# A change to a kernel

A Trainium2 kernel in raw Bass. Each change is traced through the code before it is run; then its result is given, and at the end why.

## The inputs

From the reference program:

~~~python
kernel_name = 'mk_macaron_d1_jaxref_r8_4f13b4'
~~~

The reference program's inputs, by name, type and shape:

~~~text
L0_attn_x: float32 [4, 1024, 128]
L0_attn_Wq: float32 [128, 128]
L0_attn_Wk: float32 [128, 128]
L0_attn_Wv: float32 [128, 128]
L0_attn_Wo: float32 [128, 128]
L0_attn_gamma: float32 [128]
L0_attn_beta: float32 [128]
L0_attn_Wg1: float32 [128, 8]
L0_attn_Wg2: float32 [8, 128]
L0_ffn_Wr: float32 [8, 128]
L0_ffn_br: float32 [8]
L0_ffn_W1: float32 [8, 512, 128]
L0_ffn_b1: float32 [8, 512]
L0_ffn_W2: float32 [8, 128, 512]
L0_ffn_b2: float32 [8, 128]
~~~

## The kernel

This version passes the check below. Parts that the changes do not touch are left out, as marked.

~~~python
from collections import namedtuple
from contextlib import ExitStack
import numpy as np
import concourse.bass as bass
from concourse import mybir
F32 = mybir.dt.float32
BF16 = mybir.dt.bfloat16
I32 = mybir.dt.int32
ALU = mybir.AluOpType
ACT = mybir.ActivationFunctionType
AX_X = mybir.AxisListType.X
P = 128
BATCH, SEQ, D = 4, 1024, 128
STEPS = SEQ // P
TOKEN_TILES = BATCH * STEPS
EXPERTS, FF = 8, 512
FB = FF // P
SPLIT = ((3, 5), (4, 4))
LAYERS, GROUPS = len(SPLIT), 2
# ... lines 20 to 31 left out
UNIT = list_units()
LAYER_TILES = UNIT[GROUPS].start
MAX_TILES = max(u.tiles for u in UNIT)
MAX_SLOTS = max(u.slots for u in UNIT)
# ... lines 36 to 44 stand in the diff
RING = 24
W1_BUFS = 4
LOAD_SEMS = 8
SCATTER_SEMS = 12
ROUND = 1.5 * 2.0 ** 23
RSQRT_MAGIC = float(0x5F3759DF + 0x00800000)
# ... lines 51 to 57 stand in the diff
    CONST[_name] = (_at, _width)
    _at += _width
CONST_W = _at
Step = namedtuple("Step", "n par")
BIAS_W = FF + D
def step(k):
    return Step(k, k % 2)
def wait(eng, sem, value):
    if value > 0:
        eng.wait_ge(sem, value)
class Chain:
    def __init__(self, eng, sem):
        self.eng, self.sem, self.k = eng, sem, 0
# ... lines 71 to 74 left out
def build(nc, x, w1t, bias, w2t, wrt, br, wqkv, wg1t, wg2, wo, gamma, beta, decay, const, out):
    with ExitStack() as ctx:
        def sb(name, shape, dt=F32):
            return ctx.enter_context(nc.sbuf_tensor(name, shape, dt))
        def pb(name, shape=(P, 512)):
            return ctx.enter_context(nc.psum_tensor(name, list(shape), F32))
        def sem(name):
            return ctx.enter_context(nc.semaphore(name))
# ... lines 83 to 99 left out
        decay_sb = sb("decay_sb", [P, HEADS * P])
# ... lines 101 to 103 left out
        wqkv_sb = sb("wqkv_sb", [P, 3 * D])
        wo_sb = sb("wo_sb", [P, D])
        wg_sb = sb("wg_sb", [P, D])
        gb_sb = sb("gb_sb", [P, 2])
        upper_bf = sb("upper_bf", [P, P], BF16)
        ones_bf = sb("ones_bf", [P, P], BF16)
# ... lines 110 to 123 stand in the diff
        o_gT = sb("o_gT", [P, BATCH * P])
        wg1_sb, wg2_sb = o_gT[0:HD, 0:D], o_gT[0:HD, D:2 * D]
        carry = sb("carry", [P, BATCH * D])
# ... lines 127 to 145 left out
        AHEAD, OUTPUT, ROUTED = 0, BATCH, 2 * BATCH
        LN_W = max(3 * BATCH, MAX_TILES)
        st = sb("st", [P, LN_W, 6])
        mean2, var, yy, tt, uu = (sb(n, [P, LN_W]) for n in ("mean2", "var", "yy", "tt", "uu"))
        rstd = [sb(f"rstd{i}", [P, LN_W]) for i in range(2)]
        shift = [sb(f"shift{i}", [P, LN_W]) for i in range(2)]
        bank = [pb(f"bank{i}") for i in range(8)]
        def cst(name, rows_=P):
            a, w = CONST[name]
            return const_sb[0:rows_, a:a + w]
        ident = cst("ident")
        per_batch = lambda ap, w=D: ap.rearrange("p (b d) -> p b d", b=BATCH)
        rows_v = rows[:, :].rearrange("p (t w) -> p t w", w=ROW)
        row_of = lambda t: rows[:, t * ROW:(t + 1) * ROW]
        x_of = lambda t: rows[:, t * ROW:t * ROW + D]
        n_of = lambda t: normed[:, t * D:(t + 1) * D]
        x_of_step = lambda s: rows_v[:, s * BATCH:(s + 1) * BATCH, 0:D]
        in_ring = lambda G, lo=0, hi=ROW: ring[:, G % RING * ROW + lo:G % RING * ROW + hi]
        ids_in_ring = lambda G: in_ring(G, ID_AT, ID_AT + 1).bitcast(I32)
        x_loaded = [sem(f"x_loaded{c}") for c in range(STEPS)]
        const_loaded, decay_loaded = sem("const_loaded"), sem("decay_loaded")
# ... lines 167 to 172 left out
        rnT_ready, rnT_copied, rows_kept = sem("rnT_ready"), sem("rnT_copied"), sem("rows_kept")
        logits_ready, logits_added = sem("logits_ready"), sem("logits_added")
        logits_added0 = [sem(f"logits_added0_{g}") for g in range(GROUPS)]
        ln_chain0 = [sem(f"ln_chain0_{g}") for g in range(GROUPS)]
# ... lines 177 to 180 left out
        slot_loaded = [sem(f"slot_loaded{r}") for r in range(LOAD_SEMS)]
        scattered = [sem(f"scattered{r}") for r in range(SCATTER_SEMS)]
        w1_loaded = [sem(f"w1_loaded{r}") for r in range(W1_BUFS)]
        xT_ready, xT_copied, b1_copied, slot_normed = sem("xT_ready"), sem("xT_copied"), sem("b1_copied"), sem("slot_normed")
        up_a, up_b, relu_a, relu_b = sem("up_a"), sem("up_b"), sem("relu_a"), sem("relu_b")
# ... lines 186 to 202 stand in the diff
        EARLY_SCATTERS = 6
        ROUTE_TURN = SPLIT[1][0] - 1 + 3
        xT_bank, bank_a, bank_b, y_bank = bank[0], bank[1], bank[2], bank[6]
        counts_bank = bank[5]
        router_bank = [bank[4], bank[7]]
        SMALL = 11
        wait_scattered = lambda eng, G: eng.wait_ge(scattered[G % SCATTER_SEMS], 16 * (G // SCATTER_SEMS + 1))
# ... lines 210 to 224 stand in the diff
            by_step = lambda ap: ap.rearrange("(b c p) d -> p c b d", b=BATCH, p=P)
            x_v, x1_v = by_step(x), by_step(x1)
            for c in range(STEPS):
                sp.dma_start(x_of_step(c), x_v[:, c]).then_inc(x_loaded[c], 16)
            def fill_slots(u):
                sp.dma_start(slots_in[u].rearrange("(p t) w -> p t w", p=P),
                             fill[:, :].unsqueeze(1).to_broadcast([P, UNIT[u].slots, ROW])).then_inc(slots_filled[u], 16)
# ... lines 232 to 283 left out
            for G in range(LAYERS * LAYER_TILES - SCATTER_SEMS, LAYERS * LAYER_TILES):
                wait_scattered(sp, G)
        @block.gpsimd
        def _(pool):
            pool.memset(fill[:, 0:ID_AT], 0.0).then_inc(fill_ready, 1)
            pool.memset(fill[:, ID_AT + 1:ROW], 0.0).then_inc(fill_ready, 1)
# ... lines 290 to 295 stand in the diff
                wait(pool, paused, k - 1)
                pool.memset(scratch[k % 2][:, :], 0.0).then_inc(paused, 1)
                pauses[0] += 1
            def sort_rows(u):
                unit = UNIT[u]
                pool.wait_ge(rows_kept, unit.layer * STEPS + (unit.first + unit.tiles) // BATCH)
# ... lines 302 to 311 left out
            def scatter(first, end):
                for G in range(first, end):
                    pool.wait_ge(y_done, G + 1)
                    if G >= SCATTER_SEMS:
                        wait_scattered(pool, G - SCATTER_SEMS)
                    pause()
                    pool.indirect_dma_start(
# ... lines 319 to 330 stand in the diff
                                   cst("carry_mask").unsqueeze(1).to_broadcast([P, BATCH, D]),
                                   ALU.mult).then_inc(delta_masked, 1)
# ... lines 333 to 355 stand in the diff
            scatter(LAYER_TILES + EARLY_SCATTERS, LAYERS * LAYER_TILES)
        @block.scalar
        def _(act):
# ... lines 359 to 362 left out
            nc.scalar.activation(gateT[0][:, 0:1], cst("decay_c"), ACT.Silu).then_inc(table_loaded, 1)
            def normalise(dst, src, par, col, done):
                for b in range(BATCH):
                    nc.scalar.activation(dst[:, b * D:(b + 1) * D], src(b), ACT.Identity,
                                         bias=shift[par][:, col + b:col + b + 1],
                                         scale=rstd[par][:, col + b:col + b + 1]).then_inc(done, 1)
# ... lines 369 to 372 left out
            def expert_pass(l, between):
# ... lines 374 to 385 left out
                def relu_first(G):
                    act.wait_ge(up_a, G + 1)
                    act.wait_ge(b1_copied, G + 1)
                    wait(act, down_done, G - 1)
                    for f in range(2):
                        last = nc.scalar.activation(hT_a[G % 2][:, f * P:(f + 1) * P], bank_a[:, f * P:(f + 1) * P], ACT.Relu,
                                                    bias=b1_cur[G % 2][:, f:f + 1])
                    last.then_inc(relu_a, 1)
                for G in range(base - 1, end):
                    if G - base in between:
                        between[G - base]()
                    if G + 1 < end:
                        copy_b1(G + 1)
# ... lines 399 to 420 stand in the diff
                nc.scalar.activation(gateT[s.par][:, :], bank[6][:, :], ACT.Tanh, scale=0.5).then_inc(gate_done, 1)
            def normalise_output(k):
                act.wait_ge(ln_ready, ln_turn(k) + 1)
                wait(act, onT_ready, k - 1)
                normalise(o_n, lambda b: o_all[:, b * D:(b + 1) * D], k % 2, OUTPUT, on_done)
# ... lines 426 to 432 stand in the diff
                for b in range(BATCH):
                    t, col = (k - 2) * BATCH + b, ROUTED + b
                    last = nc.scalar.activation(n_of(t), x_of(t), ACT.Identity,
                                                bias=shift[k % 2][:, col:col + 1], scale=rstd[k % 2][:, col:col + 1])
                tiles, cols = slice((k - 2) * BATCH, (k - 1) * BATCH), slice(ROUTED, ROUTED + BATCH)
                nc.scalar.activation(rows_v[:, tiles, SCALE_AT], rstd[k % 2][:, cols], ACT.Copy)
                nc.scalar.activation(rows_v[:, tiles, SHIFT_AT], shift[k % 2][:, cols], ACT.Copy).then_inc(rows_kept, 1)
# ... lines 440 to 472 stand in the diff
                    last = nc.scalar.activation(n_of(t), x_of(t), ACT.Identity, bias=shift[1][:, col:col + 1],
                                                scale=rstd[1][:, col:col + 1])
                last.then_inc(rows_kept, 1)
            act.wait_ge(table_loaded, 1)
            for r in range(SPLIT[0][0]):
                route_copy(r, r % 2, bank[r % 2])
            act.wait_ge(ln_chain0[1], SMALL + 2)
# ... lines 480 to 487 left out
            nc.scalar.activation(b1_t[:, :].rearrange("p (e f) -> p f e", f=FB),
                                 bank[7][:, D:D + EXPERTS * FB].rearrange("p (f e) -> p f e", f=FB),
                                 ACT.Copy).then_inc(wg_copied, 1)
            act.wait_ge(wg_copied, 1)
            expert_pass(0, {45: lambda: first_ahead(0)})
            first_ahead(1)
# ... lines 494 to 499 stand in the diff
                6: lambda: route_copy(STEPS + 6, 0, bank[4]), 9: lambda: normalise_routed(9),
                11: lambda: route_copy(STEPS + 7, 1, bank[4])})
        @block.vector
        def _(dve):
            def tile_stats(col, src, tiles=BATCH):
                for b in range(tiles):
                    last = nc.vector.bn_stats(st[:, col + b, :], src(b))
                return last
# ... lines 508 to 627 left out
            def expert_pass(l, between):
# ... lines 629 to 640 left out
                def relu_second(G):
# ... lines 642 to 644 left out
                    for f in range(2):
                        last = nc.vector.tensor_scalar(hT_b[G % 2][:, f * P:(f + 1) * P], bank_b[:, f * P:(f + 1) * P],
                                                       b1_cur[G % 2][:, 2 + f:3 + f], 0.0, ALU.add, ALU.max)
                    last.then_inc(relu_b, 1)
                def add_y(G):
                    dve.wait_ge(down_done, G + 1)
                    dve.wait_ge(biased, G + 1)
                    nc.vector.scalar_tensor_tensor(out=in_ring(G, 0, D), in0=y_bank[:, 0:D], scalar=0.5, in1=in_ring(G, 0, D),
                                                   op0=ALU.mult, op1=ALU.add).then_inc(y_done, 1)
                normalise_slot(base)
                for G in range(base - 1, end + 1):
# ... lines 656 to 659 left out
                    if G + 1 < end:
                        add_b2(G + 1)
                    if base <= G < end:
# ... lines 663 to 697 stand in the diff
                wait(dve, wo_ready, s.n)
                nc.vector.scalar_tensor_tensor(out=o_gT[:, :], in0=gateT[s.par][:, :], scalar=1.0, in1=o_nT[:, :],
                                               op0=ALU.add, op1=ALU.mult).then_inc(gated, 1)
            def residual(s):
                dve.wait_ge(wo_ready, s.n + 1)
                nc.vector.scalar_tensor_tensor(out=x_of_step(s.n), in0=per_batch(bank[7][:, :]), scalar=0.5, in1=x_of_step(s.n),
                                               op0=ALU.mult, op1=ALU.add).then_inc(res_done, 1)
            res_tile = lambda s: lambda b: x_of(s * BATCH + b)
            def first_stats():
                for c in range(2):
                    dve.wait_ge(x_loaded[c], 32)
                    last = tile_stats(c * BATCH, res_tile(c))
                last.then_inc(ln_chain, 1)
            def turn_small(k, first, end, lo, hi):
                for i in range(first, end):
                    small(i, lo, hi, k % 2, ln_chain, ln_turn(k) * (SMALL + 1), ln_ready)
            def output_stats(k):
                dve.wait_ge(o_done, k)
                return tile_stats(OUTPUT, lambda b: o_all[:, b * D:(b + 1) * D])
            def residual_stats(k):
                residual(step(k - 2))
                dve.wait_ge(res_done, k - 1)
                tile_stats(ROUTED, res_tile(k - 2)).then_inc(ln_chain, 1)
# ... lines 721 to 764 stand in the diff
            nc.vector.tensor_copy(ones_bf[:, :], cst("ones")).then_inc(bf_ready, 1)
            nc.vector.tensor_copy(rows_v[:, :, ID_AT].bitcast(I32), cst("token")).then_inc(ids_ready, 1)
            dve.wait_ge(router_loaded, 32)
# ... lines 768 to 774 left out
            dve.wait_ge(b2_loaded, 16)
            nc.vector.tensor_scalar(b2_sb[:, :], b2_sb[:, :], 0.5, None, ALU.mult).then_inc(b2_halved, 1)
# ... lines 777 to 782 stand in the diff
                    route(2)
            both = (OUTPUT, ROUTED + BATCH)
            expert_pass(1, {
                0: lambda: (output_stats(8), residual_stats(8), turn_small(8, 0, SMALL + 1, *both)),
                2: lambda: router_bias(5), 4: lambda: gate(step(7)), 5: lambda: residual_stats(9),
# ... lines 788 to 792 left out
        def _(pe):
            mm = nc.tensor.matmul
# ... lines 795 to 802 left out
            def transpose4(dst, src, done):
                for b in range(BATCH):
                    last = nc.tensor.transpose(dst[:, b * P:(b + 1) * P], src(b), ident)
                last.then_inc(done, 1)
# ... lines 807 to 817 left out
            def expert_pass(l, between):
# ... lines 819 to 828 left out
                def up(G):
                    pe.wait_ge(xT_copied, G + 1)
                    pe.wait_ge(w1_loaded[G % W1_BUFS], 16 * (G // W1_BUFS + 1))
                    for half, (to, before, done) in enumerate(((bank_a, relu_a, up_a), (bank_b, relu_b, up_b))):
                        wait(pe, before, G)
                        for f in range(2):
                            last = mm(to[:, f * P:(f + 1) * P], w1_ring[G % W1_BUFS][:, (2 * half + f) * P:(2 * half + f + 1) * P],
                                      slot_xT[G % 2][:, :], start=True, stop=True)
                        last.then_inc(done, 1)
                def down(G):
# ... lines 839 to 841 left out
                    for f in range(FB):
                        h = (hT_a, hT_b)[f // 2][G % 2]
                        last = mm(y_bank[:, 0:D], h[:, f % 2 * P:(f % 2 + 1) * P], w2_sb[:, bass.ds(expert[G] + f * D, D)],
                                  start=(f == 0), stop=(f == FB - 1))
                    last.then_inc(down_done, 1)
                for G in range(base - 1, end + 1):
# ... lines 848 to 852 left out
                    if G > base:
                        down(G - 1)
# ... lines 855 to 911 stand in the diff
                for b in range(BATCH):
                    last = mm(bank[7][:, b * D:(b + 1) * D], o_gT[:, b * P:(b + 1) * P], wo_sb[:, :], start=True, stop=True)
                last.then_inc(wo_ready, 1)
# ... lines 915 to 949 stand in the diff
            pe.wait_ge(router_loaded, 32)
            for g in range(GROUPS):
                for k in range(SPLIT[0][g] + 1):
                    r = UNIT[g].first // BATCH + k
                    if k < SPLIT[0][g]:
                        pe.wait_ge(rows_kept, r + 1)
                        wait(pe, rnT_copied, r - 1)
# ... lines 957 to 967 left out
            for f in range(FB):
                last = nc.tensor.transpose(bank[7][:, D + f * EXPERTS:D + (f + 1) * EXPERTS], b1_rows[:, f * P:(f + 1) * P],
                                           ident[0:EXPERTS, 0:EXPERTS])
            last.then_inc(wg_ready, 1)
            pe.wait_ge(wg_copied, 1)
            pe.wait_ge(w2_loaded, 16)
# ... lines 974 to 989 stand in the diff
                2: lambda: out_transpose(step(7)), 4: lambda: (out_product(step(7)), route_transpose(step(6))),
                5: lambda: route(6), 9: lambda: route_transpose(step(7)), 10: lambda: route(7),
                11: lambda: route_counts(3)})
def head_slopes():
    start = 2.0 ** (-2.0 ** (-(np.log2(HEADS) - 3)))
    s = np.array([start * start ** i for i in range(HEADS)], dtype=np.float32)
    return (s * np.float32(1.0 + 1e-05)).astype(np.float64)
def constants():
# ... lines 998 to 1000 left out
    per_row = np.repeat(s, HD)
    head = np.arange(P) // HD
    parts = {
        "ident": np.eye(P),
        "carry_mask": head[:, None] == head[None, :],
# ... lines 1006 to 1011 stand in the diff
        "prefer": np.tile((EXPERTS - np.arange(EXPERTS))[None, :], (P, 1)),
        "token": i[:, None] + P * (np.arange(STEPS)[:, None] + STEPS * np.arange(BATCH)[None, :]).reshape(1, -1),
        "slot_tile": np.tile(np.arange(MAX_SLOTS)[None, :], (P, 1)),
    }
    const = np.concatenate([np.asarray(parts[n], dtype=np.float64) for n in CONST], axis=1).astype(np.float32)
    return decay.transpose(1, 0, 2).reshape(P, HEADS * P).astype(np.float32), const
def kernel(**inputs):
# ... lines 1019 to 1022 left out
    w2 = a["L0_ffn_W2"].reshape(EXPERTS, D, FB, P)
# ... lines 1024 to 1046 left out
~~~

## The check

Each version is built for the chip and then run in the instruction-level simulator with its race detector on. The run must end, and the outputs must be finite and agree with the reference within bounds. A version can fail by a data race, a semaphore race, a deadlock, NaN or inf, wrong values, a read of memory that it has not written, or a refusal by the build. The simulator fills memory that was never written with NaN and refuses most reads of bytes that still belong to an earlier tile.

## Change 1, to the kernel above

~~~diff
--- before.py
+++ after.py
@@ -36,9 +36,9 @@
 NO_TOKEN = BATCH * SEQ
 HEADS = 16
 HD = D // HEADS
-PAIRS = HEADS // 2
-UH = HD * HD
-UW = HEADS * UH
+STRIPS, IN_STRIP = 4, 4
+SW = P // STRIPS
+VW = IN_STRIP * (SW + HD)
 EPS = 1e-5
 ROW = 144
 ID_AT, SCALE_AT, SHIFT_AT = D, D + 1, D + 2
@@ -51,7 +51,7 @@
 ROOT_3_8 = float(np.sqrt(3 / 8))
 CONST = {}
 _at = 0
-for _name, _width in (("ident", P), ("carry_mask", P), ("decay_q", P), ("decay_k", P), ("decay_c", 1),
+for _name, _width in (("ident", P), ("carry_mask", P), ("decay_q", P), ("decay_k", P), ("decay_c", 1), ("in_strip", IN_STRIP),
                       ("upper", P), ("ones", P),
                       *((f"not_first{n}", EXPERTS * n) for n in sorted({u.tiles for u in UNIT})),
                       ("prefer", EXPERTS), ("slot_tile", MAX_SLOTS), ("token", TOKEN_TILES)):
@@ -110,14 +110,16 @@
         xn = sb("xn", [P, BATCH * D])
         xnT = [sb(f"xnT{i}", [P, BATCH * P]) for i in range(2)]
         rnT = [sb(f"rnT{i}", [P, BATCH * P]) for i in range(2)]
-        qkv = [sb(f"qkv{i}", [P, BATCH * 3 * D]) for i in range(2)]
+        qT = sb("qT", [P, BATCH * P])
+        qz = [sb(f"qz{i}", [P, BATCH * IN_STRIP * P]) for i in range(2)]
+        kT = [sb(f"kT{i}", [P, BATCH * P]) for i in range(2)]
+        kk = [sb(f"kk{i}", [P, BATCH * D]) for i in range(2)]
+        vz = [sb(f"vz{i}", [P, BATCH * STRIPS * VW]) for i in range(2)]
+        pT = [sb(f"pT{i}", [P, HEADS * P]) for i in range(2)]
         gateT = [sb(f"gateT{i}", [P, BATCH * P]) for i in range(2)]
-        outer_all = sb("outer_all", [P, 2 * BATCH * UW])
-        outer = [outer_all[:, i * BATCH * UW:(i + 1) * BATCH * UW] for i in range(2)]
         kd = [sb(f"kd{i}", [P, BATCH * D]) for i in range(2)]
         qdT = [sb(f"qdT{i}", [P, BATCH * P]) for i in range(2)]
-        qS = [sb(f"qS{i}", [P, 512]) for i in range(3)]
-        o_in = sb("o_in", [P, BATCH * D])
+        oT = sb("oT", [P, BATCH * P])
         o_all = sb("o_all", [P, BATCH * D])
         o_n = sb("o_n", [P, BATCH * D])
         o_nT = sb("o_nT", [P, BATCH * P])
@@ -186,17 +188,18 @@
         down_done, biased, y_done = sem("down_done"), sem("biased"), sem("y_done")
         ln_chain, ln_ready, xn_done, xnT_ready, xnT_copied = (
             sem("ln_chain"), sem("ln_ready"), sem("xn_done"), sem("xnT_ready"), sem("xnT_copied"))
-        qkv_ready, qkv_done, gate_ready, gate_done = sem("qkv_ready"), sem("qkv_done"), sem("gate_ready"), sem("gate_done")
-        outer_done, kd_done, qT_ready, qdT_done = sem("outer_done"), sem("kd_done"), sem("qT_ready"), sem("qdT_done")
-        state_ready, qS_done, o_in_done = sem("state_ready"), sem("qS_done"), sem("o_in_done")
-        inter_ready, o_done, delta_ready, delta_copied, carry_done = (
-            sem("inter_ready"), sem("o_done"), sem("delta_ready"), sem("delta_copied"), sem("carry_done"))
+        q_ready, q_done, kT_ready, kT_done, kv_ready, kv_done = (
+            sem("q_ready"), sem("q_done"), sem("kT_ready"), sem("kT_done"), sem("kv_ready"), sem("kv_done"))
+        gate_ready, gate_done, kd_done, qdT_done = sem("gate_ready"), sem("gate_done"), sem("kd_done"), sem("qdT_done")
+        scores_ready, masked, o_part = sem("scores_ready"), sem("masked"), sem("o_part")
+        oT_copied, o_ready, o_done, delta_ready, delta_copied, carry_done = (
+            sem("oT_copied"), sem("o_ready"), sem("o_done"), sem("delta_ready"), sem("delta_copied"), sem("carry_done"))
         on_done, onT_ready, onT_copied, gated, wo_ready, res_done = (
             sem("on_done"), sem("onT_ready"), sem("onT_copied"), sem("gated"),
             sem("wo_ready"), sem("res_done"))
         b2_halved, carry_aged = sem("b2_halved"), sem("carry_aged")
         delta_masked = sem("delta_masked")
-        first_outer_done, table_loaded = sem("first_outer_done"), sem("table_loaded")
+        table_loaded, vz_ready, xn_scaled = sem("table_loaded"), sem("vz_ready"), sem("xn_scaled")
         WARM0, WARM1 = 3, 4
         TURNS = range(-1, STEPS)
         ln_turn = lambda k: max(k + 1, 0)
@@ -210,15 +213,12 @@
         layer_of = lambda G: G // LAYER_TILES
         unit_of = lambda G: max(u for u in range(UNITS) if UNIT[u].start <= G)
         first_of_unit = lambda G: UNIT[unit_of(G)].start == G
-        def outer_product(eng, n, half, b):
-            w = HEADS // 2
-            at = b * 3 * D + half * w * HD
-            k_ = qkv[n % 2][:, at + D:at + D + w * HD].unsqueeze(2).to_broadcast([P, w * HD, HD])
-            v_ = (qkv[n % 2][:, at + 2 * D:at + 2 * D + w * HD].rearrange("p (h e) -> p h e", e=HD)
-                  .unsqueeze(2).to_broadcast([P, w, HD, HD]))
-            u_ = outer[n % 2][:, b * UW + half * w * UH:b * UW + (half + 1) * w * UH]
-            return eng.tensor_tensor(u_.rearrange("p (h d e) -> p h d e", d=HD, e=HD),
-                                     k_.rearrange("p (h d) e -> p h d e", d=HD), v_, ALU.mult)
+        v_own = lambda s, b: (vz[s.par][:, b * STRIPS * VW:(b + 1) * STRIPS * VW]
+                              .rearrange("p (t r w) -> p t r w", t=STRIPS, r=IN_STRIP)[:, :, :, 0:HD])
+        def v_block(s, b, t, r):
+            at = (b * STRIPS + t) * VW + r * SW
+            return vz[s.par][:, at:at + SW]
+        nth = lambda s, b: BATCH * s.n + b
         block = ctx.enter_context(nc.Block())
         @block.sync
         def _(sp):
@@ -290,6 +290,8 @@
             pool.memset(fill[:, ID_AT:ID_AT + 1].bitcast(I32), NO_TOKEN).then_inc(fill_ready, 1)
             pool.memset(rows_v[:, :, SHIFT_AT + 1:ROW], 0.0).then_inc(fill_ready, 1)
             pool.memset(carry[:, :], 0.0).then_inc(carry_done, 1)
+            for z in vz:
+                pool.memset(z[:, :], 0.0).then_inc(vz_ready, 1)
             pauses = [0]
             def pause():
                 k = pauses[0]
@@ -319,12 +321,16 @@
                         x1 if layer_of(G) == 0 else out, bass.IndirectOffsetOnAxis(ap=ids_in_ring(G), axis=0),
                         in_ring(G, 0, D), None, bounds_check=NO_TOKEN - 1,
                         oob_is_err=False).then_inc(scattered[G % SCATTER_SEMS], 16)
-            def decay_keys(n):
-                pool.wait_ge(qkv_done, BATCH * (n + 1))
-                wait(pool, delta_ready, n - 1)
-                pool.tensor_tensor(per_batch(kd[n % 2][:, :]),
-                                   qkv[n % 2][:, :].rearrange("p (b w) -> p b w", b=BATCH)[:, :, D:2 * D],
+            def decay_keys(s):
+                pool.wait_ge(kv_done, 2 * (s.n + 1))
+                wait(pool, delta_ready, s.n - 1)
+                pool.tensor_tensor(per_batch(kd[s.par][:, :]), per_batch(kk[s.par][:, :]),
                                    cst("decay_k").unsqueeze(1).to_broadcast([P, BATCH, D]), ALU.mult).then_inc(kd_done, 1)
+            def decay_queries(s):
+                pool.wait_ge(q_done, s.n + 1)
+                wait(pool, o_part, STRIPS * BATCH * (s.n - 1))
+                pool.tensor_tensor(per_batch(qdT[s.par][:, :]), per_batch(qT[:, :]),
+                                   cst("decay_q").unsqueeze(1).to_broadcast([P, BATCH, P]), ALU.mult).then_inc(qdT_done, 1)
             def update_carry(n):
                 pool.wait_ge(delta_copied, n + 1)
                 pool.tensor_tensor(per_batch(carry_new[:, :]), per_batch(carry_new[:, :]),
@@ -333,23 +339,29 @@
                 pool.wait_ge(delta_masked, n + 1)
                 pool.wait_ge(carry_aged, n + 1)
                 pool.tensor_tensor(carry[:, :], carry[:, :], carry_new[:, :], ALU.add).then_inc(carry_done, 1)
-            def outer_products(n):
-                pool.wait_ge(qkv_done, BATCH * (n + 1))
-                wait(pool, state_ready, PAIRS * (n - 1))
-                for h in range(2):
-                    if n > 0 or h > 0:
-                        for b in range(BATCH):
-                            last = outer_product(pool, n, h, b)
-                        last.then_inc(outer_done, 1)
+            def normalise_ahead(k):
+                n = k + 2
+                pool.wait_ge(ln_ready, ln_turn(k) + 1)
+                pool.wait_ge(xnT_ready, n)
+                spread = lambda t: t[k % 2][:, AHEAD:AHEAD + BATCH].unsqueeze(2).to_broadcast([P, BATCH, D])
+                pool.tensor_tensor(per_batch(xn[:, :]), x_of_step(n), spread(rstd), ALU.mult).then_inc(xn_scaled, 1)
+                pool.wait_ge(xn_scaled, k + 1)
+                pool.tensor_tensor(per_batch(xn[:, :]), per_batch(xn[:, :]), spread(shift), ALU.add).then_inc(xn_done, 1)
+            def attention(k):
+                cur, nxt = step(k), step(k + 1)
+                has_cur, has_nxt = k >= 0, k + 1 < STEPS
+                if k >= 1:
+                    update_carry(k - 1)
+                if has_nxt:
+                    decay_queries(nxt)
+                    decay_keys(nxt)
+                if has_cur and k + 2 < STEPS:
+                    normalise_ahead(k)
             sort_rows(0)
             sort_rows(1)
             scatter(0, LAYER_TILES)
-            for n in range(STEPS):
-                outer_products(n)
-                if n + 1 < STEPS:
-                    decay_keys(n)
-                if n > 0:
-                    update_carry(n - 1)
+            for k in TURNS:
+                attention(k)
             sort_rows(2)
             scatter(LAYER_TILES, LAYER_TILES + EARLY_SCATTERS)
             sort_rows(3)
@@ -399,22 +411,42 @@
                         copy_xT(G + 1)
                     if G >= base:
                         relu_first(G)
-            def attn_front(s):
+            def copy_xn(s):
                 act.wait_ge(xnT_ready, s.n + 1)
                 wait(act, gate_ready, s.n - 1)
                 nc.scalar.activation(xnT[s.par][:, :], bank[5][:, :], ACT.Copy).then_inc(xnT_copied, 1)
-                if s.n >= 2:
-                    age_carry(s.n - 2)
-                wait(act, qS_done, PAIRS * (s.n - 1))
-                wait(act, outer_done, 2 * (s.n - 1) - 1)
-                if s.n == 2:
-                    act.wait_ge(first_outer_done, 1)
+            def queries(s):
+                act.wait_ge(q_ready, s.n + 1)
+                wait(act, qdT_done, s.n)
+                wait(act, scores_ready, STRIPS * BATCH * (s.n - 1))
+                nc.scalar.activation(qT[:, :], bank[4][:, :], ACT.Silu)
+                for r in range(IN_STRIP):
+                    to = qz[s.par][:, :].rearrange("p (b r i) -> p b r i", b=BATCH, r=IN_STRIP)[:, :, r, :]
+                    last = nc.scalar.activation(to, per_batch(bank[4][:, :]), ACT.Silu, scale=cst("in_strip")[:, r:r + 1])
+                last.then_inc(q_done, 1)
+            def keys(s):
+                act.wait_ge(kT_ready, s.n + 1)
+                nc.scalar.activation(kT[s.par][:, :], bank[5][:, :], ACT.Silu).then_inc(kT_done, 1)
+            def keys_values(s, half):
+                act.wait_ge(kv_ready, 2 * s.n + half + 1)
+                act.wait_ge(vz_ready, 2)
                 wait(act, kd_done, s.n - 1)
+                wait(act, o_part, STRIPS * BATCH * (s.n - 1))
                 wait(act, delta_ready, s.n - 1)
-                for b in range(BATCH):
-                    act.wait_ge(qkv_ready, BATCH * s.n + b + 1)
-                    nc.scalar.activation(qkv[s.par][:, b * 3 * D:(b + 1) * 3 * D], bank[3 + b % 2][:, 0:3 * D],
-                                         ACT.Silu).then_inc(qkv_done, 1)
+                from_ = bank[6][:, :].rearrange("p (b w) -> p b w", b=2)
+                nc.scalar.activation(per_batch(kk[s.par][:, :])[:, 2 * half:2 * half + 2], from_[:, :, 0:D], ACT.Silu)
+                for b in range(2):
+                    last = nc.scalar.activation(v_own(s, 2 * half + b), from_[:, b, D:2 * D].rearrange(
+                        "p (t r e) -> p t r e", t=STRIPS, r=IN_STRIP), ACT.Silu)
+                last.then_inc(kv_done, 1)
+            def copy_oT(s):
+                act.wait_ge(o_part, STRIPS * BATCH * (s.n + 1))
+                wait(act, o_ready, s.n)
+                nc.scalar.activation(oT[:, :], bank[7][:, :], ACT.Copy).then_inc(oT_copied, 1)
+            def copy_o(s):
+                act.wait_ge(o_ready, s.n + 1)
+                wait(act, on_done, BATCH * s.n)
+                nc.scalar.activation(o_all[:, :], bank[7][:, :], ACT.Copy).then_inc(o_done, 1)
             def gate_tanh(s):
                 act.wait_ge(gate_ready, s.n + 1)
                 wait(act, gated, s.n - 1)
@@ -426,7 +458,7 @@
             def output_copy(k):
                 act.wait_ge(onT_ready, k)
                 wait(act, gated, k - 1)
-                nc.scalar.activation(o_nT[:, :], bank[3][:, :], ACT.Identity, bias=gb_sb[:, 1:2],
+                nc.scalar.activation(o_nT[:, :], bank[5][:, :], ACT.Identity, bias=gb_sb[:, 1:2],
                                      scale=gb_sb[:, 0:1]).then_inc(onT_copied, 1)
             def normalise_routed(k):
                 act.wait_ge(ln_ready, ln_turn(k) + 1)
@@ -440,33 +472,39 @@
             def age_carry(k):
                 act.wait_ge(delta_ready, k + 1)
                 act.wait_ge(carry_done, k + 1)
-                act.wait_ge(inter_ready, k + 1)
                 nc.scalar.activation(carry[:, :], carry[:, :], ACT.Copy, scale=cst("decay_c")).then_inc(carry_aged, 1)
                 nc.scalar.activation(carry_new[:, :], bank[6][:, :], ACT.Copy).then_inc(delta_copied, 1)
-            def normalise_ahead(n, par, col):
-                wait(act, xnT_ready, n)
-                normalise(xn, lambda b: x_of(n * BATCH + b), par, col, xn_done)
             def first_ahead(n):
                 act.wait_ge(ln_ready, 1)
-                normalise_ahead(n, 0, n * BATCH)
+                wait(act, xnT_ready, n)
+                for b in range(BATCH):
+                    col = n * BATCH + b
+                    last = nc.scalar.activation(xn[:, b * D:(b + 1) * D], x_of(n * BATCH + b), ACT.Identity,
+                                                bias=shift[0][:, col:col + 1], scale=rstd[0][:, col:col + 1])
+                last.then_inc(xn_done, 1)
             def attention(k):
-                if k + 1 < STEPS:
-                    attn_front(step(k + 1))
-                else:
+                cur, nxt = step(k), step(k + 1)
+                has_cur, has_nxt = k >= 0, k + 1 < STEPS
+                if k >= 1:
                     age_carry(k - 1)
-                if 0 <= k - 3:
+                    copy_o(step(k - 1))
+                if has_nxt:
+                    copy_xn(nxt)
+                    queries(nxt)
+                    keys(nxt)
+                    keys_values(nxt, 0)
+                    keys_values(nxt, 1)
+                if k >= 3:
                     route_copy(STEPS + k - 3, step(k - 3).par, bank[4])
-                if k >= 0:
-                    gate_tanh(step(k))
-                    act.wait_ge(ln_ready, ln_turn(k) + 1)
-                if 0 <= k - 1:
+                if has_cur:
+                    gate_tanh(cur)
+                if k >= 1:
                     normalise_output(k)
-                if 0 <= k - 1:
                     output_copy(k)
-                if 0 <= k and k + 2 < STEPS:
-                    normalise_ahead(k + 2, k % 2, AHEAD)
-                if 0 <= k - 2:
+                if k >= 2:
                     normalise_routed(k)
+                if has_cur:
+                    copy_oT(cur)
             def normalise_step(r):
                 for b in range(BATCH):
                     t, col = r * BATCH + b, (r - SPLIT[0][0]) * BATCH + b
@@ -494,6 +532,7 @@
             act.wait_ge(attn_w_loaded, 16 * 6)
             for k in TURNS:
                 attention(k)
+            copy_o(step(7))
             expert_pass(1, {
                 1: lambda: route_copy(STEPS + 5, 1, bank[4]), 2: lambda: normalise_output(8),
                 3: lambda: output_copy(8), 4: lambda: normalise_routed(8),
@@ -663,35 +702,12 @@
                         relu_second(G)
                     if G > base:
                         add_y(G - 1)
-            def front(s):
-                dve.wait_ge(qT_ready, s.n + 1)
-                wait(dve, inter_ready, s.n - 1)
-                nc.vector.tensor_tensor(per_batch(qdT[s.par][:, :]), per_batch(bank[5][:, :]),
-                                        cst("decay_q").unsqueeze(1).to_broadcast([P, BATCH, P]),
-                                        ALU.mult).then_inc(qdT_done, 1)
-            def times_q(s, h):
-                q_ = qkv[s.par][:, :].rearrange("p (b w) -> p b w", b=BATCH)
-                wait(dve, o_in_done, PAIRS * s.n + h - 2)
-                dve.wait_ge(state_ready, PAIRS * s.n + h + 1)
-                q2 = q_[:, :, h * 2 * HD:(h + 1) * 2 * HD].unsqueeze(3).to_broadcast([P, BATCH, 2 * HD, HD])
-                nc.vector.tensor_tensor(qS[h % 3][:, :].rearrange("p (b a e) -> p b a e", b=BATCH, e=HD),
-                                        bank[h % 3][:, :].rearrange("p (b a e) -> p b a e", b=BATCH, e=HD),
-                                        q2, ALU.mult).then_inc(qS_done, 1)
-            def sum_d(s, h):
-                dve.wait_ge(qS_done, PAIRS * s.n + h + 1)
-                w = BATCH * 2 * HD
-                nc.vector.tensor_reduce(o_in[:, h * w:(h + 1) * w].rearrange("p (a e) -> p a e", e=HD),
-                                        qS[h % 3][:, :].rearrange("p (a d e) -> p a e d", d=HD, e=HD),
-                                        AX_X, ALU.add).then_inc(o_in_done, 1)
-            def join(s):
-                dve.wait_ge(inter_ready, s.n + 1)
-                dve.wait_ge(o_in_done, PAIRS * (s.n + 1))
-                wait(dve, on_done, BATCH * s.n)
-                w2 = 2 * HD
-                nc.vector.tensor_tensor(
-                    o_all[:, :].rearrange("p (b h w) -> p b h w", b=BATCH, w=w2),
-                    bank[7][:, :].rearrange("p (b h w) -> p b h w", b=BATCH, w=w2),
-                    o_in[:, :].rearrange("p (h b w) -> p b h w", b=BATCH, w=w2), ALU.add).then_inc(o_done, 1)
+            def mask(s, b, strip):
+                i = nth(s, b)
+                dve.wait_ge(scores_ready, STRIPS * (i + 1))
+                wait(dve, o_part, STRIPS * (i - 1))
+                at = slice(strip * IN_STRIP * P, (strip + 1) * IN_STRIP * P)
+                nc.vector.tensor_tensor(pT[i % 2][:, at], bank[strip][:, :], decay_sb[:, at], ALU.mult).then_inc(masked, 1)
             def gate(s):
                 dve.wait_ge(onT_copied, s.n + 1)
                 dve.wait_ge(gate_done, s.n + 1)
@@ -721,44 +737,37 @@
             def router_bias(s):
                 dve.wait_ge(logits_ready, STEPS + s + 1)
                 add_router_bias(s * BATCH * EXPERTS, bank[4], BATCH, logits_added)
-            def first_outer():
-                dve.wait_ge(qkv_done, BATCH)
-                for b in range(BATCH):
-                    last = outer_product(nc.vector, 0, 0, b)
-                last.then_inc(first_outer_done, 1)
             def attention(k):
                 here = step(k)
-                if k >= 0:
-                    cols = []
-                    if k + 2 < STEPS:
-                        dve.wait_ge(x_loaded[k + 2], 32)
-                        last = tile_stats(AHEAD, res_tile(k + 2))
-                        cols.append(AHEAD)
-                    if 0 <= k - 1:
-                        last = output_stats(k)
-                        cols.append(OUTPUT)
-                    times_q(here, 0)
-                    if 0 <= k - 2:
-                        residual_stats(k)
-                        cols.append(ROUTED)
-                    else:
-                        last.then_inc(ln_chain, 1)
-                    lo, hi = min(cols), max(cols) + BATCH
-                    for h in range(PAIRS):
-                        turn_small(k, 2 * h, min(2 * h + 1, SMALL + 1), lo, hi)
-                        if h + 1 < PAIRS:
-                            times_q(here, h + 1)
-                        turn_small(k, 2 * h + 1, min(2 * h + 2, SMALL + 1), lo, hi)
-                        sum_d(here, h)
-                if k == -1:
-                    first_outer()
-                if k + 1 < STEPS:
-                    front(step(k + 1))
-                if 0 <= k:
-                    join(here)
-                if 0 <= k - 1:
+                if k < 0:
+                    return
+                cols = []
+                for strip in range(STRIPS):
+                    mask(here, 0, strip)
+                if k + 2 < STEPS:
+                    dve.wait_ge(x_loaded[k + 2], 32)
+                    last = tile_stats(AHEAD, res_tile(k + 2))
+                    cols.append(AHEAD)
+                if k >= 1:
+                    last = output_stats(k)
+                    cols.append(OUTPUT)
+                for strip in range(STRIPS):
+                    mask(here, 1, strip)
+                if k >= 2:
+                    residual_stats(k)
+                    cols.append(ROUTED)
+                else:
+                    last.then_inc(ln_chain, 1)
+                lo, hi = min(cols), max(cols) + BATCH
+                turn_small(k, 0, 2, lo, hi)
+                for b in range(2, BATCH):
+                    for strip in range(STRIPS):
+                        mask(here, b, strip)
+                        i = 2 + 5 * (b - 2) + 2 * strip
+                        turn_small(k, i, min(i + 2, SMALL + 1, 7 + 5 * (b - 2)), lo, hi)
+                if k >= 1:
                     gate(step(k - 1))
-                if 0 <= k - 3:
+                if k >= 3:
                     router_bias(k - 3)
             dve.wait_ge(const_loaded, 16)
             nc.vector.tensor_copy(upper_bf[:, :], cst("upper"))
@@ -777,6 +786,7 @@
             dve.wait_ge(b2_halved, 1)
             chain_at = lambda first, end: lambda: turn_small(-2, first, end, 0, 2 * BATCH)
             expert_pass(0, {41: first_stats, 42: chain_at(0, 3), 43: chain_at(3, 6), 44: chain_at(6, 9), 45: chain_at(9, SMALL + 1)})
+            dve.wait_ge(decay_loaded, 16)
             for k in TURNS:
                 attention(k)
                 if k == ROUTE_TURN:
@@ -855,57 +865,71 @@
                     if G - base in between:
                         between[G - base]()
             def norm_transpose(s):
-                pe.wait_ge(xn_done, BATCH * (s.n + 1))
-                wait(pe, qdT_done, s.n)
+                pe.wait_ge(xn_done, s.n + 1)
+                wait(pe, onT_copied, s.n - 2)
                 transpose4(bank[5], lambda b: xn[:, b * D:(b + 1) * D], xnT_ready)
-            def project(s, b):
+            def query_product(s):
                 pe.wait_ge(xnT_copied, s.n + 1)
-                wait(pe, qkv_done, BATCH * s.n + b - 1)
-                if b == 0:
-                    wait(pe, onT_copied, s.n - 2)
-                if b == 1:
-                    wait(pe, logits_added, s.n - 4)
-                mm(bank[3 + b % 2][:, 0:3 * D], xnT[s.par][:, b * P:(b + 1) * P], wqkv_sb[:, :],
-                   start=True, stop=True).then_inc(qkv_ready, 1)
+                wait(pe, logits_added, s.n - 4)
+                mm(bank[4][:, :], wqkv_sb[:, 0:D], xnT[s.par][:, :], start=True, stop=True).then_inc(q_ready, 1)
+            def key_product(s):
+                pe.wait_ge(xnT_copied, s.n + 1)
+                mm(bank[5][:, :], wqkv_sb[:, D:2 * D], xnT[s.par][:, :], start=True, stop=True).then_inc(kT_ready, 1)
+            def key_value_product(s, half):
+                pe.wait_ge(xnT_copied, s.n + 1)
+                wait(pe, kv_done, 2 * s.n + half)
+                if half == 0:
+                    wait(pe, delta_copied, s.n - 1)
+                for b in range(2):
+                    at = (2 * half + b) * P
+                    last = mm(bank[6][:, b * 2 * D:(b + 1) * 2 * D], xnT[s.par][:, at:at + P], wqkv_sb[:, D:3 * D],
+                              start=True, stop=True)
+                last.then_inc(kv_ready, 1)
             def gate_product(s):
-                if s.n == 0:
-                    pe.wait_ge(y_done, LAYER_TILES)
+                pe.wait_ge(kv_done, 2 * min(s.n + 2, STEPS))
                 wait(pe, delta_copied, s.n)
                 mm(bank[6][:, :], wg_sb[:, :], xnT[s.par][:, :], start=True, stop=True).then_inc(gate_ready, 1)
-            def state_product(s, h):
-                if s.n == 0 and h == 0:
-                    pe.wait_ge(first_outer_done, 1)
-                if s.n > 0 or h >= PAIRS // 2:
-                    pe.wait_ge(outer_done, 2 * s.n + h // (PAIRS // 2))
-                before = PAIRS * s.n + h - 3 if h >= 3 else PAIRS * (s.n - 1) + 6 + h if h < 2 else PAIRS * (s.n - 1) + 5
-                wait(pe, qS_done, before + 1)
-                for a in range(2):
-                    u = outer[s.par][:, :].rearrange("p (b w) -> p b w", b=BATCH)[:, :, (2 * h + a) * UH:(2 * h + a + 1) * UH]
-                    to = bank[h % 3][:, :].rearrange("p (b a w) -> p b a w", b=BATCH, a=2)[:, :, a, :]
-                    last = mm(to, decay_sb[:, (2 * h + a) * P:(2 * h + a + 1) * P], u, start=True, stop=True)
-                last.then_inc(state_ready, 1)
-            def inter_product(s):
-                pe.wait_ge(qdT_done, s.n + 1)
-                pe.wait_ge(carry_done, s.n + 1)
-                wait(pe, res_done, s.n - 1)
-                for b in range(BATCH):
-                    last = mm(bank[7][:, b * D:(b + 1) * D], qdT[s.par][:, b * P:(b + 1) * P], carry[:, b * D:(b + 1) * D],
-                              start=True, stop=True)
-                last.then_inc(inter_ready, 1)
+            def score_products(s, b):
+                i = nth(s, b)
+                if b == 0:
+                    pe.wait_ge(q_done, s.n + 1)
+                    pe.wait_ge(kT_done, s.n + 1)
+                wait(pe, masked, STRIPS * i)
+                for t in range(STRIPS):
+                    rows_ = slice(t * SW, (t + 1) * SW)
+                    mm(bank[t][:, :], kT[s.par][rows_, b * P:(b + 1) * P],
+                       qz[s.par][rows_, b * IN_STRIP * P:(b + 1) * IN_STRIP * P], start=True, stop=True).then_inc(scores_ready, 1)
+            def output_products(s, b):
+                i = nth(s, b)
+                if b == 0:
+                    pe.wait_ge(carry_done, s.n + 1)
+                    pe.wait_ge(qdT_done, s.n + 1)
+                    pe.wait_ge(kv_done, 2 * (s.n + 1))
+                    wait(pe, o_done, s.n)
+                    wait(pe, res_done, s.n - 1)
+                pe.wait_ge(masked, STRIPS * (i + 1))
+                cols = slice(b * P, (b + 1) * P)
+                mm(bank[7][:, cols], carry[:, cols], qdT[s.par][:, cols], start=True, stop=False)
+                for r in range(IN_STRIP):
+                    for t in range(STRIPS):
+                        h = IN_STRIP * t + r
+                        last = mm(bank[7][t * SW:(t + 1) * SW, cols], v_block(s, b, t, r),
+                                  pT[i % 2][:, h * P:(h + 1) * P], start=False, stop=(r == IN_STRIP - 1))
+                        if r == IN_STRIP - 1:
+                            last.then_inc(o_part, 1)
+            def output_transpose(s):
+                pe.wait_ge(oT_copied, s.n + 1)
+                transpose4(bank[7], lambda b: oT[:, b * P:(b + 1) * P], o_ready)
             def carry_product(s):
                 pe.wait_ge(kd_done, s.n + 1)
                 pe.wait_ge(gate_done, s.n + 1)
                 for b in range(BATCH):
-                    v_ = qkv[s.par][:, b * 3 * D + 2 * D:(b + 1) * 3 * D]
-                    last = mm(bank[6][:, b * D:(b + 1) * D], kd[s.par][:, b * D:(b + 1) * D], v_, start=True, stop=True)
+                    last = mm(bank[6][:, b * D:(b + 1) * D], kd[s.par][:, b * D:(b + 1) * D], v_own(s, b), start=True, stop=True)
                 last.then_inc(delta_ready, 1)
-            def q_transpose(s):
-                pe.wait_ge(qkv_done, BATCH * (s.n + 1))
-                transpose4(bank[5], lambda b: qkv[s.par][:, b * 3 * D:b * 3 * D + D], qT_ready)
             def out_transpose(s):
                 pe.wait_ge(on_done, BATCH * (s.n + 1))
-                wait(pe, onT_copied, s.n)
-                transpose4(bank[3], lambda b: o_n[:, b * D:(b + 1) * D], onT_ready)
+                pe.wait_ge(kT_done, min(s.n + 3, STEPS))
+                transpose4(bank[5], lambda b: o_n[:, b * D:(b + 1) * D], onT_ready)
             def out_product(s):
                 pe.wait_ge(gated, s.n + 1)
                 pe.wait_ge(o_done, min(s.n + 2, STEPS))
@@ -915,35 +939,47 @@
             def route_transpose(s):
                 pe.wait_ge(rows_kept, STEPS + s.n + 1)
                 wait(pe, logits_added, s.n)
+                pe.wait_ge(q_done, min(s.n + 5, STEPS))
                 transpose4(bank[4], lambda b: n_of(s.n * BATCH + b), rnT_ready)
             def attention(k):
                 cur, nxt = step(k), step(k + 1)
-                has_cur, has_nxt = 0 <= k < STEPS, 0 <= k + 1 < STEPS
-                for h in range(PAIRS):
-                    if has_cur:
-                        state_product(cur, h)
-                    if h == 0 and 0 <= k - 2 < STEPS:
-                        out_product(step(k - 2))
-                    if has_nxt:
-                        if h == 0 and k >= 0:
-                            norm_transpose(nxt)
-                        if 1 <= h <= BATCH:
-                            project(nxt, h - 1)
-                        if h == BATCH + 2:
-                            q_transpose(nxt)
-                    if has_cur and h == BATCH + 1:
-                        gate_product(cur)
-                    if 0 <= k - 3 and h == BATCH + 2:
-                        route_transpose(step(k - 3))
+                has_cur, has_nxt = k >= 0, k + 1 < STEPS
                 if has_cur:
-                    inter_product(cur)
-                    if k + 1 < STEPS:
-                        carry_product(cur)
-                if 0 <= k - 1 < STEPS:
-                    out_transpose(step(k - 1))
-                if 0 <= k - 3:
+                    score_products(cur, 0)
+                if k >= 1:
+                    output_transpose(step(k - 1))
+                if has_nxt and k >= 0:
+                    norm_transpose(nxt)
+                if has_cur:
+                    score_products(cur, 1)
+                if has_nxt:
+                    query_product(nxt)
+                    key_product(nxt)
+                if k >= 2:
+                    out_product(step(k - 2))
+                if has_nxt:
+                    key_value_product(nxt, 0)
+                if has_cur:
+                    output_products(cur, 0)
+                    score_products(cur, 2)
+                if has_nxt:
+                    key_value_product(nxt, 1)
+                if k >= 3:
+                    route_transpose(step(k - 3))
+                if has_cur:
+                    output_products(cur, 1)
+                    score_products(cur, 3)
+                    gate_product(cur)
+                    output_products(cur, 2)
+                if k >= 3:
                     s = step(k - 3)
                     route_product(STEPS + s.n, s.par, bank[4], 0)
+                if has_cur:
+                    if has_nxt:
+                        carry_product(cur)
+                    output_products(cur, 3)
+                if k >= 1:
+                    out_transpose(step(k - 1))
             pe.wait_ge(const_loaded, 16)
             keep_warm(WARM0)
             keep_warm_by_columns(WARM1)
@@ -974,16 +1010,17 @@
             pe.wait_ge(rows_sorted[0], 16 * UNIT[0].tiles)
             keep_warm_by_columns(WARM1)
             expert_pass(0, {46: lambda: norm_transpose(step(0))})
-            pe.wait_ge(decay_loaded, 16)
+            pe.wait_ge(y_done, LAYER_TILES)
             for k in TURNS:
                 attention(k)
                 if k == ROUTE_TURN:
-                    pe.wait_ge(qdT_done, k + 2)
+                    pe.wait_ge(onT_copied, k)
                     route_counts(2)
                     pe.wait_ge(counts_read[2], 1)
+            output_transpose(step(7))
             out_product(step(6))
             route_transpose(step(5))
-            pe.wait_ge(qS_done, STEPS * PAIRS)
+            pe.wait_ge(masked, STRIPS * BATCH * STEPS)
             route = lambda s: route_product(STEPS + s, s % 2, bank[4], 0)
             expert_pass(1, {
                 0: lambda: route(5),
@@ -1006,6 +1043,7 @@
         "decay_q": np.exp(-per_row[:, None] * (i[None, :] + 1)),
         "decay_k": np.exp(-per_row[None, :] * (P - 1 - i[:, None])),
         "decay_c": np.exp(-per_row[:, None] * P),
+        "in_strip": head[:, None] % IN_STRIP == np.arange(IN_STRIP)[None, :],
         "upper": diff > 0,
         "ones": np.ones((P, P)),
         **{f"not_first{n}": np.tile((np.arange(EXPERTS * n) % n != 0)[None, :], (P, 1)) for n in {u.tiles for u in UNIT}},
~~~

### Trace

1. Hunks in order.
- Constants: `PAIRS, UH, UW` go; `STRIPS=IN_STRIP=4`, `SW=32`, `VW=160`. CONST gains `in_strip` (4 columns).
- Buffers: `qkv, outer_all, qS, o_in` go; `qT, qz, kT, kk, vz, pT, oT` come.
- Semaphores: 9 go, 13 come.
- Helpers: `outer_product` goes; `v_own, v_block, nth` come.
- Pool: zeroes `vz`; `decay_keys` is rewritten; `decay_queries` and `normalise_ahead` are added.
- ACT: separate `queries, keys, keys_values, copy_oT, copy_o`; `output_copy` reads bank 5; `age_carry` loses its `inter_ready` wait.
- DVE: `mask` replaces `times_q, sum_d, join`; the turn is reordered; the `decay_loaded` wait arrives here.
- PE: scores in banks 0-3, q in 4, xnT/kT/onT in 5, kv/gate/delta in 6, output in 7; tail waits change.
- `constants` gains the mask.

2. Space and names. Removed: 12288+32768+6144+2048 = 53248 B. Added: 2048+16384+4096+4096+20480+16384+2048 = 65536 B, plus 16 B of constants. Growth is 12304 B per partition. The rest of the allocation is partly left out, so no total can be formed. Any use of a removed name in omitted lines is likewise unseen.

3. Is the algebra right? For head h=4t+r, `qz` holds silu(q·mask), and silu(0)=0. Strip t contracts 32 rows of `kT` with `qz`, giving bank[t][j, r·128+i], which lines up with `decay_sb[:, h*P]` since `at` starts at strip·512. `v_own` sits at r·40 and `v_block` at r·32 with width 32, so the own values land at offset 8r. For r=3 the window is 96..128: own 120..128; r=2 occupies 80..88, outside. For r=0 the window is 0..32, and r=1 begins at 40. The zeros come from Pool's memset, awaited by `act.wait_ge(vz_ready, 2)`. The output is [e,i], transposed back later. Correct.

4. PSUM accumulation in bank 7. `mm(bank[7][:, cols], carry..., start=True, stop=False)` writes all four quadrants and sets the bits on its columns. The strip products with `start=False` then add, four per quadrant. The next batch's start clears bits bank-wide, but the previous batch's group is already finished; the Trainium skill (PSUM) states that data survive the clear. Closed.

5. Tiling legality. The scores use K=32 at partitions 0/32/64/96 and write four different banks. The skill's PSUM page forbids different row tiles in one bank at once; here each row tile has its own bank. The output strips are column tiles with M=32 starting at 0/32/64/96, disjoint partitions of one bank, which that page permits. TensorE's page names those four starts. `carry_product` gives `v_own` as a [P,4,4,8] moving operand against a 128-column output; the element counts match, though whether the builder insists on equal shapes is not shown.

6. Does `age_carry(k-1)` overwrite `carry` while PE still reads it? The `inter_ready` wait is gone, and `carry_product` precedes `output_products(cur, 3)` in PE order, so `delta_ready` does not cover batch 3's read. On ACT, however, turn k-1 ended with `copy_oT`, which has `act.wait_ge(o_part, STRIPS * BATCH * (s.n + 1))`. For k=1 that is 16, every output product of step 0. ACT is FIFO, so the ageing follows. Pool's later write waits for `carry_aged`. Closed by the `copy_oT` wait.

7. Bank 7 over turn k=3. `output_transpose(2)` waits `oT_copied` 3; `copy_o(2)` gives `o_done` 3; `out_product(1)` waits `o_done` min(3,8)=3; DVE's `residual(1)` gives `res_done` 2; `output_products(3,0)` waits `o_done` 3 and `res_done` 2. Each reader finishes before the next writer.

8. Bank 5. `norm_transpose(4)` in turn 3 waits `onT_copied` 2, the copy of `out_transpose(1)` from turn 2. `key_product(4)` waits `xnT_copied` 5. `out_transpose(2)` waits `kT_done` 5, from `keys(4)`. At turn 0, `norm_transpose(1)` has no positive `onT_copied` wait, but `score_products(0,0)` before it waits `kT_done` 1. At turn 6 PE waits `onT_copied` 6 before the counts, and `output_copy(6)` supplies it. `out_transpose(7)` lost its `onT_copied` wait, but `on_done` 32 comes from ACT after `output_copy(7)`.

9. Banks 4 and 6. `query_product(4)` in turn 3 waits `xnT_copied` 5; `copy_xn(4)` follows `queries(3)` on ACT, so the old q is read. From s=5 on, `logits_added` s-4 covers the router's use. `route_transpose(k-3)` waits `q_done` k+2. Bank 6 goes kv half 0, half 1 (`kv_done` 2s+1), gate (`kv_done` 2(k+2)), delta (`gate_done` k+1), next kv (`delta_copied` k). The first use follows `pe.wait_ge(y_done, LAYER_TILES)`.

10. SBUF reuse. `qz` by `scores_ready` 16(s-1); `kT` by the same ACT wait earlier in `queries`; `qT` by `qdT_done` s; `qdT` by `o_part` 16(s-1); `kk` by `kd_done`; `vz` by `o_part` and `delta_ready`; `pT[i%2]` by `o_part` 4(i-1); `oT` by `o_ready` s; `o_all` by `on_done` 4s. Each value equals exactly the use two steps (or one) back.

11. Does Pool's new reading of `rstd[k%2]` race with DVE's rewrite in turn k+2? DVE first runs `mask(k+2, 0)`, which needs the scores, hence `q_done` k+3, hence `xnT` of step k+2, hence Pool's `xn_done` k+3. Ordered. `xn_done` is raised by ACT (1, 2) and then Pool; Pool's first raise needs `xnT_ready` 2, which follows the wait for 2, so no mixing. The in-place second pass waits `xn_scaled`.

12. Deadlock, turn k. PE: score 0 → DVE mask 0; `output_transpose(k-1)` needs `copy_oT` of the previous ACT turn; `copy_o` frees DVE's `output_stats`; `norm_transpose` needs Pool's previous turn; `out_product(k-2)` needs `gated` k-1 from DVE's previous turn; it frees `residual_stats`. `output_products(cur,0)` needs `update_carry(k-1)`, fed by `age_carry` at the start of the ACT turn. ACT's `output_copy` needs PE's last item, which needs `normalise_output`, fed by DVE's chain inside masks 2 and 3. DVE's `gate(k-1)` comes after. No cycle.

13. Loop counts. `turn_small` covers 0-2, then 2-4, 4-6, 6-7, empty, 7-9, 9-11, 11-12, empty: all twelve. Tail: `masked` 4·4·8=128 is reached; `copy_o(step(7))` gives `o_done` 8 for `out_product(6)`; `route_transpose(5)` waits `rows_kept` 14, given by `normalise_routed(7)`. `turn_small(8)` rewrites `rstd[0]` only after `o_done` 8, later than ACT turn 6.

14. Weighing. No fault was found in the printed lines. The riskiest access is the in-place ageing of `carry` beside batch 3's product, closed by the `o_part` wait in `copy_oT`. What remains is the unseen space total and the builder's view of the strip operands. The forecast is that the version passes.

Verdict before the run: it passes the check (chance of passing: 79 in 100).

### Result

The version passed the check. It also gave the right result on a Trainium2 chip.

## Why change 1 passed

A near version failed with a data race:

~~~text
PsumBankConflict: PSUM bank conflict (core 0): PE WRITE(bank6) and the earlier DVE READ(bank6) both use PSUM bank 6, partitions 0-31, and nothing orders them: the earlier instruction is DVE instruction #384 and engine PE is only synchronized with DVE instructions through #383.
[cut]
~~~

From that version to this one:

~~~diff
--- before.py
+++ after.py
@@ -1011,4 +1011,5 @@
             keep_warm_by_columns(WARM1)
             expert_pass(0, {46: lambda: norm_transpose(step(0))})
+            pe.wait_ge(y_done, LAYER_TILES)
             for k in TURNS:
                 attention(k)
~~~

Bank 6 is where the change could most easily have broken. `y_bank` is `bank[6]`, and `add_y` on VectorE reads it to the end of the first `expert_pass`. The old attention's first bank 6 write was `gate_product`, protected by `if s.n == 0: pe.wait_ge(y_done, LAYER_TILES)`. The change makes `key_value_product(nxt, 0)` of turn -1 the first writer. Its own waits do not cover the read: `xnT_copied` comes from ACT, which has not waited for the last `add_y`, and `kv_done` 0 and `delta_copied` -1 are skipped. The wait now stands before `for k in TURNS:`. Each `add_y` raises `y_done`, so `LAYER_TILES` means the layer's last read is complete.

The near version differs only by that line. Its message names a PE write and DVE read #384 on bank 6, with PE synchronized through #383. These are likely the first key/value product and the last `add_y`; the message names no source line. The rule is on the PSUM skill page: two engines may not use one bank and quadrant together. The message applies it.

Later, within the attention turns, `kv_done`, `gate_done` and `delta_copied` order bank 6. The chip result is a separate run of this version; no chip run of the near version is shown.

The trace in hindsight. Step 9 decided it: "The first use follows `pe.wait_ge(y_done, LAYER_TILES)`", though it did not name `add_y` as the reader protected. Step 9 also has one false value: after the delta of step k it gives "next kv (`delta_copied` k)". The next key/value product is that of step k+2, and `wait(pe, delta_copied, s.n - 1)` then asks for k+1; the ordering holds.

Steps 2, 5 and 14 left open the space total, removed names in left-out lines, and the builder's view of the strip operands and of the [P,4,4,8] `v_own`. The pass settles these for this build, and the chip result shows the operands work there.

To carry over. When a change puts a new first writer ahead of the old one in a PSUM bank shared with an earlier phase, check that the wait for that phase's last reader now stands before the new writer.
